# A change to a kernel

A Trainium2 kernel in raw Bass for eight cores. Each change is traced through the code before it is run; then its result is given, and at the end why.

## The inputs

From the reference program:

~~~python
kernel_name = 'mk_seq_preln_d1_jaxref_1024_4da2b6'
~~~

The reference program's inputs, by name, type and shape, before any split over the cores:

~~~text
L0_attn_hidden_states: float32 [8, 2048, 1024]
L0_attn_Wq: float32 [1024, 1024]
L0_attn_bq: float32 [1024]
L0_attn_Wk: float32 [1024, 1024]
L0_attn_bk: float32 [1024]
L0_attn_Wv: float32 [1024, 1024]
L0_attn_bv: float32 [1024]
L0_attn_Wo: float32 [1024, 1024]
L0_attn_bo: float32 [1024]
L0_ffn_wqkv: float32 [2, 1024, 1536]
L0_ffn_q_scale: float32 [2, 64]
L0_ffn_k_scale: float32 [2, 64]
L0_ffn_wo: float32 [2, 512, 1024]
L0_ffn_ln_g: float32 [2, 1024]
L0_ffn_ln_b: float32 [2, 1024]
L0_ffn_w1: float32 [2, 1024, 5460]
L0_ffn_b1: float32 [2, 5460]
L0_ffn_w2: float32 [2, 2730, 1024]
L0_ffn_b2: float32 [2, 1024]
~~~

## The kernel

This version passes the check below. Parts that the changes do not touch are left out, as marked.

~~~python
import contextlib
import numpy as np
import ml_dtypes
import concourse.bass as bass
import concourse.mybir as mybir
from concourse.bass_utils import run_bass_kernel_spmd
F32 = mybir.dt.float32
BF16 = mybir.dt.bfloat16
AF = mybir.ActivationFunctionType
ALU = mybir.AluOpType
AX = mybir.AxisListType
BF = ml_dtypes.bfloat16
N = 2048
DM = 1024
NT = 16
DC = 8
HID = 2730
NU = 22
# ... lines 19 to 42 left out
def _inner_xpos_tables():
# ... lines 44 to 50 left out
    scale = base[None, :] ** power[:, None]
    scale = np.concatenate([scale, scale], -1)
    return (np.cos(freqs) * scale, np.sin(freqs) * scale,
            np.cos(freqs) / scale, np.sin(freqs) / scale)
# ... lines 55 to 134 left out
    def up(self, *key, by=1):
        self.count += by
        self.table[key] = self.count
        return self.handle, by
    def at(self, *key):
        return self.handle, self.table[key] if self.known else 1
# ... lines 141 to 151 left out
def build_program(values, known):
# ... lines 153 to 170 left out
    dw = {nm: nc.dram_tensor(nm, list(sh), F32, kind="ExternalInput").ap()
# ... lines 172 to 177 left out
    def sem(name):
        return Sem(stack.enter_context(nc.semaphore(name)), values.setdefault(name, {}), known)
    def ring(name, n):
        return [sem(f"{name}{i}") for i in range(n)]
    with stack:
        SC = [PSUM("SC0", [128, 1024], F32), PSUM("SC1", [128, 1024], F32)]
        CX = PSUM("CX", [128, 1024], F32)
        FL = PSUM("FL", [128, 1024], F32)
        BANK = [t[:, h * 512:(h + 1) * 512] for t in (SC[0], SC[1], CX, FL) for h in range(2)]
        mats = SB("mats", [128, 640], BF16); matsf = SB("matsf", [128, 256], F32)
        idb, R_OT, R_IT, hsum, mean = [mats[:, i * 128:(i + 1) * 128] for i in range(5)]
        idf, swap = matsf[:, 0:128], matsf[:, 128:256]
# ... lines 190 to 199 left out
        nmean = SB("nmean", [128, 2], F32); nmr = SB("nmr", [128, 2], F32); lnv = SB("lnv", [128, 2], F32); rstd = SB("rstd", [128, 2], F32)
# ... lines 201 to 204 left out
        va = SB("va", [128, NT, 8, 3, 64], BF16, outer)
# ... lines 206 to 208 left out
        hT = SB("hT", [128, DC, N], BF16, outer)
# ... lines 210 to 223 left out
        ctxT = SB("ctxT", [128, DC, N], BF16, outer)
        wvo = SB("wvo", [128, DC, 1024], BF16, outer)
        h0 = SB("h0", [128, 1024], F32, outer)
        fourth = contextlib.ExitStack()
        h0s = [h0, SB("h0b", [128, 1024], F32, fourth)]
# ... lines 229 to 240 left out
        xfT = SB("xfT", [128, DC, 2052], F32, inner)
        xb = SB("xb", [128, DC, 2052], BF16, inner)
# ... lines 243 to 254 left out
        wvi = SB("wvi", [128, DC, 512], BF16, wvi_st)
# ... lines 256 to 258 left out
        hn = SB("hn", [128, DC, 1024], BF16, inner)
# ... lines 260 to 266 left out
        vi = SB("vi", [128, 4, NT, 3, 64], BF16, vst)
# ... lines 268 to 297 left out
        XS = [ctxT.bitcast(F32)[:, i, :] for i in range(8)]
        HT = lambda c, t0, w: hT[:, c, t0:t0 + w]
        XB = lambda c, t0, w: xb[:, c, t0 + (c < 4):t0 + (c < 4) + w]
        XF = lambda c, t0, w: xfT[:, c, t0 + (c < 4):t0 + (c < 4) + w]
        cst = sem("const_loaded"); idl = sem("idb_loaded"); ini = sem("memset_done"); vones = sem("va_ones")
        x_ld = ring("x_loaded", 8)
        bst = sem("row_stats"); rlv = sem("row_lnvar"); rrs = sem("row_rstd"); h_rdy = sem("h_ready")
        h_tp = sem("h_transposed"); hT_ev = sem("hT_evicted")
        wv_ld = ring("wv_loaded", 8); v_mm = sem("v_mm"); v_ev = sem("v_evicted")
        bvr = sem("bv_loaded")
# ... lines 308 to 311 left out
        def sp_ln1(e):
# ... lines 313 to 330 left out
            for t in range(8, NT):
                sp_x_tile(e, t)
        V_ORDER = ([(t, 0) for t in range(4)] + [(t, 1) for t in range(4)]
                   + [(t, h) for t in range(4, NT) for h in range(2)])
        V_STEP = {th: n for n, th in enumerate(V_ORDER)}
        def dve_row_stats(e, ph, t, src):
            if t >= 2:
                e.wait_ge(*h_rdy.at(t - 2) if ph == 0 else h0_rdy.at(t - 2))
            for i in range(2):
                e.bn_stats(bns[:, t % 2, i * 6:(i + 1) * 6],
                           src[:, i * 512:(i + 1) * 512]).then_inc(*bst.up(ph, t, i))
            e.wait_ge(*bst.at(ph, t, 1))
            e.bn_aggr(bnm[:, t % 2, :], bns[:, t % 2, :]).then_inc(*bst.up(ph, t))
            e.wait_ge(*bst.at(ph, t))
            e.tensor_scalar(nmean[:, t % 2:t % 2 + 1], bnm[:, t % 2, 0:1], -1.0, None, ALU.mult,
                            ALU.bypass).then_inc(*bst.up(ph, t, "neg"))
        def act_row_rstd(e, ph, t):
            e.wait_ge(*bst.at(ph, t))
            e.activation(lnv[:, t % 2:t % 2 + 1], bnm[:, t % 2, 1:2], AF.Ln,
                         bias=eps5).then_inc(*rlv.up(ph, t))
            e.wait_ge(*rlv.at(ph, t))
            i = t % 2
            e.activation(rstd[:, i:i + 1], lnv[:, i:i + 1], AF.Exp, scale=-0.5).then_inc(*rrs.up(ph, t))
            e.wait_ge(*bst.at(ph, t, "neg"))
            e.wait_ge(*rrs.at(ph, t))
            e.activation(nmr[:, i:i + 1], rstd[:, i:i + 1], AF.Identity,
                         scale=nmean[:, i:i + 1]).then_inc(*rrs.up(ph, t, "mean"))
            e.wait_ge(*rrs.at(ph, t, "mean"))
        def dve_ln1(e):
# ... lines 360 to 363 left out
            for t in range(NT + 5):
                if t < NT:
                    e.wait_ge(*x_ld[t % 8].at(t))
                    dve_row_stats(e, 0, t, XS[t % 8])
                s, r = divmod(t - 6, 4)
                for j in (2 * s, 2 * s + 1):
                    if r == 0 and 0 <= s < 4:
                        dve_qk_raw(e, 0, j)
                    elif r == 1 and 0 <= s < 4:
                        dve_qk_sin(e, 0, j)
                    elif r == 2 and 0 <= s < 4:
                        dve_qk_max(e, 0, j)
                if 5 <= t < NT + 5:
# ... lines 377 to 381 left out
        def dve_v_evict(e, n):
# ... lines 383 to 385 left out
            e.tensor_tensor(va[:, t, :, 2 * h, :], pairs(BANK[n % 4]), pairs(b_rep[:, h * 512:(h + 1) * 512]),
                            ALU.add).then_inc(*v_ev.up(n))
        def act_ln1(e):
# ... lines 389 to 391 left out
            for t in range(NT + 1):
                if t < NT:
                    i = t % 2
                    act_row_rstd(e, 0, t)
                    if t >= 2:
                        e.wait_ge(*h_tp.at(t - 2))
                    e.activation(h1[i], XS[t % 8], AF.Identity, bias=nmr[:, i:i + 1],
                                 scale=rstd[:, i:i + 1]).then_inc(*h_rdy.up(t))
                if t >= 1:
                    e.wait_ge(*h_tp.at(t - 1))
                    e.copy(hT[:, :, (t - 1) * 128:t * 128],
                           TP1[(t - 1) % 2].rearrange("p (c n) -> p c n", c=DC)).then_inc(*hT_ev.up(t - 1))
            act_bound(e, 0)
        TP1 = [BANK[4].bitcast(BF16), BANK[5].bitcast(BF16)]
        def pool_ln1(e):
            for h in range(2):
                for c in range(0, DC, 2):
                    e.dma_start(wvo[:, c:c + 2, h * 512:(h + 1) * 512],
# ... lines 410 to 423 left out
            for c in range(DC):
                if c == 0:
                    e.wait_ge(*v_mm.at(2 * NT - 1))
                e.dma_start(wvo[:, c, :], dw["wo_r"][c]).then_inc(*wo_ld.up(c, by=16))
        def pe_v(e, n):
# ... lines 429 to 432 left out
            for c in range(DC):
                if t == 0 and c % 2 == 0:
                    e.wait_ge(*wv_ld[4 * h + c // 2].at("wv"))
                i = e.matmul(BANK[n % 4], HT(c, t * 128, 128), wvo[:, c, h * 512:(h + 1) * 512],
                             start=c == 0, stop=c == 7)
            i.then_inc(*v_mm.up(n))
        def pe_ln1(e):
            e.wait_ge(*idl.at("idb"))
            for t in range(NT + 4):
                s, r = divmod(t - 4, 4)
# ... lines 443 to 445 left out
                if t < NT:
# ... lines 447 to 449 left out
                    for c in range(DC):
# ... lines 451 to 453 left out
                if 3 <= t < NT + 3:
                    pe_v(e, 2 * t - 6)
                    pe_v(e, 2 * t - 5)
                if 0 <= s < 4:
                    for j in (2 * s, 2 * s + 1):
                        if r == 0:
                            pe_qk_proj(e, 0, j, 0, 8)
                        elif r == 1:
# ... lines 462 to 464 left out
        qk_mm = sem("qk_mm"); qk_raw = sem("qk_raw"); qk_rot = sem("qk_rot"); qk_sin = sem("qk_sin")
        qk_sq = sem("qk_squared"); qk_nrm = sem("qk_norm"); qk_max = sem("qk_max"); qk_out = sem("qk_out")
        bd_q = sem("bound_qk"); bd_p = sem("bound_prod"); bd_sw = sem("bound_swap")
        bd_m = sem("bound_max"); bd_l = sem("bound_ln"); bd_e = sem("bound_exp"); bd_n = sem("bound_neg")
        wo_ld = sem("wo_loaded")
        FLB = [FL[:, 0:512], FL[:, 512:1024]]
# ... lines 471 to 477 left out
        def pe_qk_proj(e, g, j, c0, c1):
            s, i = divmod(j, 2)
            if c0 == 0:
# ... lines 481 to 484 left out
                elif g >= 1:
                    e.wait_ge(*qk_max.at(g - 1, j + 6))
                    e.wait_ge(*bd_m.at(g - 1))
                if g == 0:
                    e.wait_ge(*hT_ev.at(4 * s + 3))
            for c in range(c0, c1):
# ... lines 491 to 494 left out
        def dve_qk_raw(e, g, j):
            s, i = divmod(j, 2)
# ... lines 497 to 500 left out
            e.tensor_scalar(qraw[i], FLB[i], b, None, ALU.add, ALU.bypass).then_inc(*qk_raw.up(g, j, 0))
            if j >= 2:
                e.wait_ge(*qk_out.at(g, j - 2))
            elif g >= 1:
                e.wait_ge(*qk_out.at(g - 1, j + 6))
            e.scalar_tensor_tensor(t1[i], FLB[i], b, cosO[:, s * 512:(s + 1) * 512], ALU.add,
# ... lines 507 to 510 left out
        def dve_qk_sin(e, g, j):
            s, i = divmod(j, 2)
# ... lines 513 to 515 left out
        def pool_qk_square(e, g, j):
# ... lines 517 to 520 left out
            elif g >= 1:
                e.wait_ge(*qk_nrm.at(g - 1, j + 6))
            e.tensor_tensor(sq[i], qraw[i], qraw[i], ALU.mult).then_inc(*qk_sq.up(g, j))
        def pool_qk_sum(e, g, j):
            s, i = divmod(j, 2)
            e.wait_ge(*qk_sin.at(g, j))
            if g >= 2 and j == 0:
                e.wait_ge(*sc_mm.at(g - 2, 63))
            e.tensor_tensor((qT, kT)[i][g % 2][:, s * 512:(s + 1) * 512], t1[i], t2[i],
                            ALU.add).then_inc(*qk_out.up(g, j))
        def pe_qk_norm(e, g, j):
            e.wait_ge(*qk_sin.at(g, j))
            e.wait_ge(*qk_sq.at(g, j))
            e.matmul(FLB[j % 2], hsum, sq[j % 2], start=True, stop=True).then_inc(*qk_nrm.up(g, j))
        def dve_qk_max(e, g, j):
            s, i = divmod(j, 2)
            e.wait_ge(*qk_nrm.at(g, j))
            if g >= 1 and j == 0:
                e.wait_ge(*bd_q.at(g - 1))
            e.tensor_reduce(qmax[:, 4 * i + s:4 * i + s + 1], FLB[i], AX.X,
                            ALU.max).then_inc(*qk_max.up(g, j))
        def dve_bound(e, g):
            e.wait_ge(*qk_max.at(g, 7))
            if g >= 1:
                e.wait_ge(*bd_p.at(g - 1))
            e.tensor_reduce(qk2, qmax.rearrange("p (i s) -> p i s", i=2), AX.X,
                            ALU.max).then_inc(*bd_q.up(g))
            e.wait_ge(*bd_q.at(g))
            if g >= 1:
                e.wait_ge(*bd_n.at(g - 1))
            e.tensor_tensor(pmax[:, 0:1], qk2[:, 0:1], qk2[:, 1:2], ALU.mult).then_inc(*bd_p.up(g))
            e.wait_ge(*bd_sw.at(g))
            e.tensor_tensor(pmax[:, 1:2], pmax[:, 0:1], FL[:, 0:1], ALU.max).then_inc(*bd_m.up(g))
            e.wait_ge(*bd_e.at(g))
            if g >= 2:
                e.wait_ge(*ex.at(g - 2, 63))
            e.tensor_scalar(negB[:, g % 2:g % 2 + 1], pmax[:, 3:4], -1.0, None, ALU.mult,
                            ALU.bypass).then_inc(*bd_n.up(g))
        def pe_bound(e, g):
            e.wait_ge(*bd_p.at(g))
            e.matmul(FL[:, 0:1], swap, pmax[:, 0:1], start=True, stop=True).then_inc(*bd_sw.up(g))
        def act_bound(e, g):
            e.wait_ge(*bd_m.at(g))
            e.activation(pmax[:, 2:3], pmax[:, 1:2], AF.Ln).then_inc(*bd_l.up(g))
            e.wait_ge(*bd_l.at(g))
            e.activation(pmax[:, 3:4], pmax[:, 2:3], AF.Exp, bias=ln125, scale=0.5).then_inc(*bd_e.up(g))
        sc_mm = sem("scores"); ex = sem("exp"); cx_mm = sem("ctx_mm"); cx_ev = sem("ctx_evicted")
        dn_a = sem("den_a_moved"); dn_b = sem("den_b_moved"); dn_r = sem("den_recip"); cx_out = sem("ctx_out")
        def pe_score(e, g, n):
            s, kc = divmod(n, 16)
            if g >= 1 or n >= 2:
                e.wait_ge(*ex.at(*(g, n - 2) if n >= 2 else (g - 1, n + 62)))
            if n == 0:
                e.wait_ge(*qk_out.at(g, 7))
            for h in range(2):
                p = slice(64 * h, 64 * h + 64)
                m = e.matmul(SC[n % 2][:, h * 512:(h + 1) * 512], kT[g % 2][p, kc * 128:(kc + 1) * 128],
                             qT[g % 2][p, s * 512:(s + 1) * 512], start=True, stop=True)
            m.then_inc(*sc_mm.up(g, n))
        def v_ones(v, t, g, h):
            return v[:, t, g, h:h + 2, :].rearrange("p a d -> p (a d)")
        def pe_ctx(e, g, n):
            s, kc = divmod(n, 16)
            e.wait_ge(*ex.at(g, n))
            for h in range(2):
                if kc == 0 and (g or s):
                    e.wait_ge(*cx_ev.at(*((g, s - 1) if s else (g - 1, 3)), h))
                m = e.matmul(CX[:, h * 512:(h + 1) * 512], v_ones(va, kc, g, h),
                             E[n % 4][:, h * 512:(h + 1) * 512], start=kc == 0, stop=kc == 15)
            if kc == 15:
                m.then_inc(*cx_mm.up(g, s))
        def pe_outer(e):
            e.wait_ge(*v_ev.at(2 * NT - 1))
            e.wait_ge(*vones.at("ones"))
            for g in range(DC):
                for n in range(64):
                    pe_score(e, g, n)
                    if g + 1 < DC:
                        j, r = divmod(n, 7)
                        if r == 2 and j >= 1 and j <= 8:
                            pe_qk_rot(e, g + 1, j - 1)
                        if r == 4 and j >= 1 and j <= 8:
                            pe_qk_norm(e, g + 1, j - 1)
                        if j < 8:
                            c0 = r + 1 if r else 0
# ... lines 606 to 611 stand in the diff
                        if n >= d:
                            pe_ctx(e, g, n - d)
                        elif g >= 1:
                            pe_ctx(e, g - 1, n - d + 64)
            for n in (61, 62, 63):
                pe_ctx(e, 7, n)
        def act_exp(e, g, n):
            if n == 0:
                e.wait_ge(*bd_n.at(g))
            e.wait_ge(*sc_mm.at(g, n))
            e.activation(E[n % 4], SC[n % 2], AF.Exp, bias=negB[:, g % 2:g % 2 + 1],
                         scale=0.125).then_inc(*ex.up(g, n))
        def act_outer(e):
# ... lines 625 to 630 stand in the diff
            before = (g, s - 1) if s else (g - 1, 3) if g else None
            if before:
                e.wait_ge(*dn_r.at(*before, 3))
            e.wait_ge(*cx_ev.at(g, s, 0))
            e.dma_start(lden[0:64, :], CA[64:128, :]).then_inc(*dn_a.up(g, s, by=16))
            e.wait_ge(*cx_ev.at(g, s, 1))
            e.dma_start(lden[64:128, :], CB[0:64, :]).then_inc(*dn_b.up(g, s, by=16))
        def dve_ctx_evict(e, g, s):
            e.wait_ge(*cx_mm.at(g, s))
            if g or s:
                e.wait_ge(*cx_out.at(*(g, s - 1, 1) if s else (g - 1, 3, 1)))
            e.tensor_copy(CA, CX[:, 0:512]).then_inc(*cx_ev.up(g, s, 0))
            e.tensor_copy(CB, CX[:, 512:1024]).then_inc(*cx_ev.up(g, s, 1))
        def dve_ctx_recip(e, g, s, part):
            e.wait_ge(*dn_a.at(g, s))
            e.wait_ge(*dn_b.at(g, s))
            c = slice(part * 128, (part + 1) * 128)
            e.reciprocal(rden[:, c], lden[:, c]).then_inc(*dn_r.up(g, s, part))
        def dve_ctx_scale(e, g, s):
            e.wait_ge(*dn_r.at(g, s, 3))
            for h, c in ((0, CA), (1, CB)):
                p = slice(64 * h, 64 * h + 64)
                e.tensor_tensor(ctxT[p, g, s * 512:(s + 1) * 512], c[p, :], rden[p, :],
                                ALU.mult).then_inc(*cx_out.up(g, s, h))
        def dve_outer(e):
            for g in range(DC):
                for n in range(64):
                    if n % 16 == 2 and (g or n >= 16):
                        dve_ctx_evict(e, *(g, n // 16 - 1) if n >= 16 else (g - 1, 3))
                    if g + 1 < DC:
                        j, r = divmod(n, 7)
                        if r == 0 and j >= 1 and j <= 8:
                            dve_qk_raw(e, g + 1, j - 1)
                        if r == 2 and j >= 1 and j <= 8:
# ... lines 665 to 670 stand in the diff
                        dve_ctx_scale(e, *(g, n // 16 - 1) if n >= 16 else (g - 1, 3))
# ... lines 672 to 677 stand in the diff
        def pool_outer(e):
            for g in range(1, DC):
                for j in range(8):
                    pool_qk_square(e, g, j)
                    pool_qk_sum(e, g, j)
                if g + 3 < DC:
# ... lines 684 to 690 stand in the diff
                e.dma_start(sb, dconst[nm]).then_inc(*tab_ld.up(l, by=16))
        XT = xt + [xt3]
        def sp_x_again(e, t):
            if t >= 4:
                e.wait_ge(*x1_st[t % 4].at(t - 4))
                e.wait_ge(*h0_rdy.at(t - 4))
            e.dma_start(XT[t % 4], x_d[t * 128:(t + 1) * 128, :]).then_inc(*xo_ld[t % 4].up(t, by=16))
        def sp_oproj(e):
            e.wait_ge(*v_ev.at(2 * NT - 1))
            e.dma_start(b_rep, dw["bo_rep"]).then_inc(*bor.up("bo", by=16))
            for g in range(DC):
                for s in range(4):
                    sp_den(e, g, s)
                    if g == 7 and s == 0:
                        e.wait_ge(*qk_out.at(7, 7))
                        e.wait_ge(*qk_nrm.at(7, 7))
                        for t in range(4):
                            sp_x_again(e, t)
                        sp_tables(e, 0)
            for t in range(NT):
                if 4 <= t + 3 < NT:
                    sp_x_again(e, t + 3)
                e.wait_ge(*x1.at(t, 1))
                e.dma_start(x1s_d[t * 128:(t + 1) * 128, :], XT[t % 4]).then_inc(*x1_st[t % 4].up(t, by=16))
        def pool_x_bo(e, t):
            e.wait_ge(*xo_ld[t % 4].at(t))
            e.tensor_tensor(XT[t % 4], XT[t % 4], b_rep, ALU.add).then_inc(*xbo.up(t))
        def pool_oproj(e):
            e.wait_ge(*bor.at("bo"))
            for t in range(4):
                pool_x_bo(e, t)
            e.wait_ge(*cx_mm.at(7, 3))
            e.memset(xfT[:, :, 0:1], 0.0).then_inc(*col0.up("xf"))
            e.memset(xb[:, :, 0:1], 0.0).then_inc(*col0.up("xb"))
            pool_wvi(e, 0)
            e.wait_ge(*cx_out.at(7, 3, 1))
            for h in range(3):
                pool_wqi(e, 0, h)
            for t in range(1, NT + 3):
# ... lines 730 to 790 stand in the diff
        qi_mm = sem("qi_mm"); qi_raw = sem("qi_raw"); qi_rot = sem("qi_rot"); qi_sin = sem("qi_sin")
        qi_sq = sem("qi_squared"); qi_nrm = sem("qi_norm"); qi_ln = sem("qi_norm_ln")
        qi_rn = sem("qi_rnorm"); qi_sum = sem("qi_sum"); qi_out = sem("qi_out")
        nbi = sem("inner_bound")
        def dve_inner_bound(e):
            e.wait_ge(*cst.at("all"))
            e.tensor_scalar(qka, qks, -1.0, None, ALU.mult, ALU.bypass).then_inc(*nbi.up("neg"))
            e.wait_ge(*nbi.at("neg"))
            e.tensor_tensor(qka, qka, qks, ALU.max).then_inc(*nbi.up("abs"))
            e.wait_ge(*nbi.at("abs"))
            e.tensor_reduce(smax, qka.rearrange("p (a d) -> p a d", a=4), AX.X,
                            ALU.max).then_inc(*nbi.up("max"))
            e.wait_ge(*nbi.at("max"))
            e.scalar_tensor_tensor(negBi, smax[:, 0:4:2], -8.0, smax[:, 1:4:2], ALU.mult,
                                   ALU.mult).then_inc(*nbi.up("all"))
        def pool_wvi(e, l):
            for c in range(DC):
                e.dma_start(wvi[:, c, :], dw["wv_i"][l, c]).then_inc(*wvi_ld.up(l, by=16))
        def pool_wqi(e, l, h):
            p, i = divmod(h, 2)
            if h >= 3:
                e.wait_ge(*qi_mm.at(l, (h - 3) // 2, 6 + (h - 3) % 2))
            slot = (8 * l + h) % 3
            e.dma_start(wqi[slot], dw["wqkv_qk"][l, 4 * i + p]).then_inc(*wqi_ld[slot].up(l, h, by=16))
        def pool_woi(e, l):
            e.wait_ge(*si_mm.at(l, 53))
            for p in range(4):
                e.dma_start(woi[:, p, :], dw["wo_i"][l, p]).then_inc(*woi_ld.up(l, by=16))
        def pe_vi(e, l, t):
            if l == 0:
                if t == 0:
                    e.wait_ge(*x1.at(NT - 1, 1))
                e.wait_ge(*xb_rdy.at(t))
            elif t == 0:
                e.wait_ge(*w2_xb.at(l - 1, 0, 7, 1))
            elif t == 8:
                e.wait_ge(*w2_xb.at(l - 1, 1, 7, 1))
            if t >= 4:
                e.wait_ge(*(vi_evA, vi_evB)[t % 2].at(l, t - 4))
            for c in range(DC):
                if t == 0 and c == 0:
                    e.wait_ge(*wvi_ld.at(l))
                m = e.matmul(BANK[t % 4], XB(c, t * 128, 128), wvi[:, c, :], start=c == 0, stop=c == 7)
            m.then_inc(*vi_mm.up(l, t))
        def vi_parts(t):
            return vi[:, :, t, 0:3:2, :], BANK[t % 4].rearrange("p (h a d) -> p a h d", h=2, a=4)
        def dve_vi(e, l, t):
            e.wait_ge(*vi_mm.at(l, t))
            e.tensor_copy(*vi_parts(t)).then_inc(*vi_evA.up(l, t))
        def act_vi(e, l, t):
            e.wait_ge(*vi_mm.at(l, t))
            e.copy(*vi_parts(t)).then_inc(*vi_evB.up(l, t))
        def prev_pair(l, p, j):
            return (l, p, j - 2) if j >= 2 else (l, p - 1, j + 6) if p else (l - 1, 3, j + 6) if l else None
        def pe_qi_proj(e, l, p, j, c0, c1):
            s, i = divmod(j, 2)
            before = prev_pair(l, p, j)
            if c0 == 0:
# ... lines 849 to 855 stand in the diff
                    e.wait_ge(*xb_rdy.at(4 * s + 3))
                elif p == 0 and l == 1 and s >= 2:
                    e.wait_ge(*w2_xb.at(l - 1, 1, 7, 1))
                if before:
                    e.wait_ge(*qi_ln.at(*before))
                    e.wait_ge(*qi_sin.at(*before))
            for c in range(c0, c1):
                m = e.matmul(FLB[i], wqi[(8 * l + 2 * p + i) % 3][:, c * 128:(c + 1) * 128], XB(c, s * 512, 512),
                             start=c == 0, stop=c == 7)
            if c1 == 8:
                m.then_inc(*qi_mm.up(l, p, j))
        def dve_qi_raw(e, l, p, j):
            s, i = divmod(j, 2)
            before = prev_pair(l, p, j)
            e.wait_ge(*qi_mm.at(l, p, j))
            if before:
                e.wait_ge(*qi_sq.at(*before))
                e.wait_ge(*qi_out.at(*before))
            e.tensor_copy(qri[i], FLB[i]).then_inc(*qi_raw.up(l, p, j, 0))
            e.scalar_tensor_tensor(u1[i], FLB[i], (qs_sb, ks_sb)[i][:, l:l + 1],
                                   (cq8, ckb)[i][:, s * 512:(s + 1) * 512], ALU.mult,
                                   ALU.mult).then_inc(*qi_raw.up(l, p, j))
        def pe_qi_rot(e, l, p, j):
            e.wait_ge(*qi_raw.at(l, p, j))
            e.matmul(FLB[j % 2], R_IT, qri[j % 2], start=True, stop=True).then_inc(*qi_rot.up(l, p, j))
        def dve_qi_sin(e, l, p, j):
            s, i = divmod(j, 2)
            before = prev_pair(l, p, j)
            e.wait_ge(*qi_rot.at(l, p, j))
            if before:
                e.wait_ge(*qi_sum.at(*before))
            e.scalar_tensor_tensor(u2[i], FLB[i], (qsr_sb, ksr_sb)[i][:, l:l + 1],
                                   (sq8, skb)[i][:, s * 512:(s + 1) * 512], ALU.mult,
                                   ALU.mult).then_inc(*qi_sin.up(l, p, j))
        def dve_qi_square(e, l, p, j):
            before = prev_pair(l, p, j)
            e.wait_ge(*qi_raw.at(l, p, j, 0))
            if before:
                e.wait_ge(*qi_nrm.at(*before))
            e.tensor_tensor(sqi[j % 2], qri[j % 2], qri[j % 2], ALU.mult).then_inc(*qi_sq.up(l, p, j))
        def pe_qi_norm(e, l, p, j):
            e.wait_ge(*qi_sin.at(l, p, j))
            e.wait_ge(*qi_sq.at(l, p, j))
            e.matmul(FLB[j % 2], hsum, sqi[j % 2], start=True, stop=True).then_inc(*qi_nrm.up(l, p, j))
        def act_qi_rnorm(e, l, p, j):
            before = prev_pair(l, p, j)
            e.wait_ge(*qi_nrm.at(l, p, j))
            if before:
                e.wait_ge(*qi_out.at(*before))
            e.activation(rn[j % 2], FLB[j % 2], AF.Ln, bias=eps18).then_inc(*qi_ln.up(l, p, j))
            e.wait_ge(*qi_ln.at(l, p, j))
            e.activation(rn[j % 2], rn[j % 2], AF.Exp, scale=-0.5).then_inc(*qi_rn.up(l, p, j))
        def pool_qi_sum(e, l, p, j):
            e.wait_ge(*qi_sin.at(l, p, j))
            e.tensor_tensor(u1[j % 2], u1[j % 2], u2[j % 2], ALU.add).then_inc(*qi_sum.up(l, p, j))
        def dve_qi_out(e, l, p, j):
            s, i = divmod(j, 2)
            e.wait_ge(*qi_rn.at(l, p, j))
            e.wait_ge(*qi_sum.at(l, p, j))
            if p >= 2 and j == 0:
                e.wait_ge(*si_mm.at(l, 18 * (p - 1) - 1))
            e.tensor_tensor((qi, ki)[i][p % 2][:, s * 512:(s + 1) * 512], u1[i], rn[i],
                            ALU.mult).then_inc(*qi_out.up(l, p, j))
        VI_STEPS = [(2 * i, 2 * i + 1) for i in range(6)] + [(12 + i,) for i in range(4)]
        def pe_vi_phase(e, l):
            for i, tiles in enumerate(VI_STEPS):
                if i >= 2:
                    pe_qi_norm(e, l, 0, i - 2)
                pe_vi(e, l, tiles[0])
                if i < 8:
                    pe_qi_proj(e, l, 0, i, 0, 8)
                for t in tiles[1:]:
                    pe_vi(e, l, t)
                if 1 <= i <= 8:
                    pe_qi_rot(e, l, 0, i - 1)
        def dve_vi_phase(e, l):
            if l == 0:
                for t in (12, 13, 14, 15):
                    e.wait_ge(*x1_st[t % 4].at(t))
            e.wait_ge(*tab_ld.at(l))
# ... lines 936 to 956 left out
        si_mm = sem("inner_scores"); ei = sem("inner_exp"); msk = sem("inner_masked")
        ci_mm = sem("inner_ctx_mm"); ci_ev = sem("inner_ctx_evicted"); di_l = sem("inner_den_ln")
        di_r = sem("inner_den_recip"); ci_out = sem("inner_ctx_out")
        wi_mm = sem("inner_wo_mm"); wi_add = sem("inner_wo_added"); wi_xb = sem("inner_wo_xb")
        wi_xa = sem("inner_wo_xb_act")
        def unit(M):
            p, m = divmod(M, 18)
# ... lines 964 to 972 left out
        def pe_iscore(e, l, M):
# ... lines 974 to 981 left out
            for kc, q0, n, col, w in parts:
                for h in range(2):
                    r = slice(64 * h, 64 * h + 64)
                    q = s * 512 + q0
                    i = e.matmul(SC[M % 2][:, h * 512 + col:h * 512 + col + n],
# ... lines 987 to 989 left out
        def act_iexp(e, l, M):
# ... lines 991 to 994 left out
            src = SC[M % 2].rearrange("p (h n) -> p h n", h=2)
            e.activation(exps(M)[:, :, 0:width], src[:, :, 0:width], AF.Exp,
                         bias=negBi[:, l:l + 1]).then_inc(*ei.up(l, M))
# ... lines 998 to 1008 left out
        def pe_ictx(e, l, M):
# ... lines 1010 to 1013 left out
            for k, (kc, q0, n, col, w) in enumerate(parts):
                first, final = m == FIRST_UNIT[s], m == LAST_UNIT[s] and k == len(parts) - 1
                for h in range(2):
                    e.matmul(CX[64 * h:64 * h + 64, q0:q0 + n], vi[:, p, kc, 2 * h, :],
                             exps(M)[:, h, col:col + n], start=first, stop=final)
                for h in range(2):
                    i = e.matmul(CX[64 * h:64 * h + 64, 512 + q0:512 + q0 + n], ones,
# ... lines 1021 to 1023 left out
        def dve_ictx_evict(e, l, p, s):
# ... lines 1025 to 1030 left out
            e.tensor_copy(CAi, CX[:, 0:512]).then_inc(*ci_ev.up(l, p, s, 0))
            e.tensor_copy(CBi, CX[:, 512:1024]).then_inc(*ci_ev.up(l, p, s))
        def act_irecip(e, l, p, s):
# ... lines 1034 to 1040 left out
            e.activation(rdi, rdi, AF.Exp, scale=-1.0).then_inc(*di_r.up(l, p, s))
# ... lines 1042 to 1051 left out
        def pe_iwo(e, l, s, c):
# ... lines 1053 to 1058 left out
            elif s or c >= 2:
# ... lines 1060 to 1064 left out
        def dve_iwo_add(e, l, s, c):
            e.wait_ge(*wi_mm.at(l, s, c))
            x = xfT[:, c, 1 + s * 512:1 + (s + 1) * 512]
            e.tensor_tensor(x, FLB[c % 2], x, ALU.add).then_inc(*wi_add.up(l, s, c))
        def pool_iwo_cast(e, l, s, c):
            e.wait_ge(*wi_add.at(l, s, c))
            sl = slice(1 + s * 512, 1 + (s + 1) * 512)
            e.tensor_copy(xb[:, c, sl], xfT[:, c, sl]).then_inc(*wi_xb.up(l, s, c))
        def act_iwo_cast(e, l, c):
            e.wait_ge(*wi_add.at(l, 1, c))
            e.copy(xb[:, c, 513:1025], xfT[:, c, 513:1025]).then_inc(*wi_xa.up(l, c))
        def pe_iattn(e, l):
            for M in range(72 + 3):
                if M < 72:
                    p, m = divmod(M, 18)
                    pe_iscore(e, l, M)
                    i, odd = divmod(m, 2)
# ... lines 1082 to 1098 left out
        def dve_iattn(e, l):
            for M in range(72):
                p, m = divmod(M, 18)
                i, odd = divmod(m, 2)
# ... lines 1103 to 1127 left out
        def act_iattn(e, l):
            for M in range(72):
                p, m = divmod(M, 18)
                i, odd = divmod(m, 2)
# ... lines 1132 to 1151 left out
        def pool_iattn(e, l):
            for M in range(72):
                p, m = divmod(M, 18)
                i, odd = divmod(m, 2)
# ... lines 1156 to 1169 left out
        ln_x2 = sem("ln_squared"); ln_sm = sem("ln_sums"); ln_sx = sem("ln_sum_x"); ln_mu = sem("ln_mean"); ln_ms = sem("ln_mean_sq")
        ln_vr = sem("ln_var"); ln_ln = sem("ln_var_ln"); ln_rs = sem("ln_rstd")
        ln_xc = sem("ln_centered"); ln_xd = sem("ln_centered_dve"); ln_xm = sem("ln_scaled"); hn_rdy = sem("hn_ready")
        def act_square(e, l, s, c):
# ... lines 1174 to 1176 left out
            elif l:
                e.wait_ge(*ln_sm.at(l - 1, 3))
            e.activation(x2[c], XF(c, s * 512, 512), AF.Square).then_inc(*ln_x2.up(l, s, c))
        def ln_bank(s):
            return FL if s in (0, 3) else CX
        def pe_ln_sums(e, l, s, part):
# ... lines 1183 to 1186 left out
            for c in range(DC):
# ... lines 1188 to 1194 left out
        def dve_ln_var(e, l, s):
# ... lines 1196 to 1202 left out
            e.scalar_tensor_tensor(rs[s % 2], ps[:, 512:1024], 1e-5, rs[s % 2], ALU.add,
# ... lines 1204 to 1209 left out
        def act_ln_rstd(e, l, s):
# ... lines 1211 to 1213 left out
            e.activation(rs[s % 2], rs[s % 2], AF.Exp, scale=-0.5).then_inc(*ln_rs.up(l, s))
# ... lines 1215 to 1244 left out
        def act_ln_out(e, l, ms, k):
# ... lines 1246 to 1249 left out
            e.activation(hn[:, c, (s % 2) * 512:(s % 2 + 1) * 512], ln_xcb(ms, k), AF.Identity,
                         bias=lnb_sb[:, l, c:c + 1], scale=lng_sb[:, l, c:c + 1]).then_inc(*hn_rdy.up(l, s, c))
        def pe_iwo_rest(e, l):
            for c in range(DC):
# ... lines 1254 to 1321 left out
        w1_ld = ring("w1_loaded", 5); f_a = sem("ffn_a"); f_g = sem("ffn_g"); f_gl = sem("ffn_gelu")
        f_h = sem("ffn_h"); w2_ld = ring("w2_loaded", 5); w2_mm = sem("ffn_out"); w2_add = sem("ffn_added")
        w2_xb = sem("ffn_xb"); w2_hd = sem("ffn_w2_half"); h2_z = sem("h2_zero")
# ... lines 1325 to 1332 left out
        def pool_w1(e, l, ms, k):
            u, i = divmod(k, 2)
            if ms == 0 and 5 <= k < 8:
                e.wait_ge(*si_mm.at(l, 71))
            elif ms == 0 and k >= 8 or ms and k >= 5:
                v, h = divmod(k - (8 if ms == 0 and k < 13 else 5), 2)
                e.wait_ge(*(f_a, f_g)[h].at(l, ms, v, 1))
            elif ms:
                e.wait_ge(*f_a.at(l, 0, NU - 1, 1))
            src = dw["w1l_t"][l, 0] if u == NU - 1 else dw[("w1a_t", "w1g_t")[i]][l, u]
            e.dma_start(w1[w1_slot(ms, k)], src).then_inc(*w1_sem(ms, k).up("w1", l, ms, k, by=16))
        def pool_w2(e, l, ms, k):
# ... lines 1345 to 1347 left out
            elif ms:
# ... lines 1349 to 1352 left out
            gq, hb = divmod(k, 2)
            e.dma_start(w2[slot], dw["w2_t"][l, gq][:, hb * 1408:(hb + 1) * 1408]).then_inc(
                *w2_ld[slot].up(l, ms, k, by=16))
        def pe_ffn_unit(e, l, ms, n):
            u, hf = FFN_ORDER[ms][n]
            for i, f in ((0, f_a), (1, f_g))[:1 if u == NU - 1 else 2]:
                k = 2 * u + i
                ps = SC[i][:, n % 2 * 512:(n % 2 + 1) * 512]
# ... lines 1361 to 1364 left out
                elif ms == 0:
                    e.wait_ge(*ei.at(l, 71))
                for c in range(DC):
# ... lines 1368 to 1372 left out
        def act_ffn_unit(e, l, ms, n):
            u, hf = FFN_ORDER[ms][n]
            b = slice(n % 2 * 512, (n % 2 + 1) * 512)
            if n >= 2:
                e.wait_ge(*f_h.at(l, ms, *FFN_ORDER[ms][n - 2]))
            if u < NU - 1:
                e.wait_ge(*f_g.at(l, ms, u, hf))
                e.activation(gg[n % 2], SC[1][:, b], AF.Gelu,
                             bias=b1g_sb[:, l, u:u + 1]).then_inc(*f_gl.up(l, ms, u, hf))
            else:
                e.wait_ge(*f_a.at(l, ms, u, hf))
                e.activation(gg[n % 2][0:64, :], SC[0][64:128, b], AF.Gelu,
                             bias=b1g_sb[64:128, l, u:u + 1]).then_inc(*f_gl.up(l, ms, u, hf))
        def dve_ffn_unit(e, l, ms, n):
            u, hf = FFN_ORDER[ms][n]
            b = slice(n % 2 * 512, (n % 2 + 1) * 512)
            e.wait_ge(*f_gl.at(l, ms, u, hf))
            e.wait_ge(*f_a.at(l, ms, u, hf))
            r = slice(0, 64 if u == NU - 1 else 128)
            if u == NU - 1:
                e.wait_ge(*h2_z.at(l))
            e.scalar_tensor_tensor(h2[r, u, hf * 512:(hf + 1) * 512], SC[0][r, b], b1a_sb[r, l, u:u + 1],
                                   gg[n % 2][r, :], ALU.add, ALU.mult).then_inc(*f_h.up(l, ms, u, hf))
        FIN_UNITS = tuple(range(4, 44, 5))
        xr = [xb.rearrange("p c n -> p (c n)").bitcast(F32)[:, t * 1024:(t + 1) * 1024] for t in range(8)]
        xr_ld, o_st = x_ld, xo_ld + x1_st
        f_tp = sem("out_transposed"); f_o = sem("out_added")
# ... lines 1400 to 1423 left out
        def pool_ffn_in(e, l, ms):
            if ms == 0:
                for k in range(8, W1_TILES):
# ... lines 1427 to 1429 left out
                    elif k < 24:
                        pool_iwo_cast(e, l, 3, k - 16)
                    elif k < 29:
                        pool_w2(e, l, ms, k - 24)
                    elif k == 29:
# ... lines 1435 to 1439 left out
        def w2_bank(gq, hf):
            return (CX, FL)[gq % 2][:, hf * 512:(hf + 1) * 512]
        def pe_ffn_out(e, l, ms):
            for gq in range(DC):
                if gq >= 2:
                    e.wait_ge(*w2_add.at(l, ms, gq - 2, 1))
                elif l and ms:
                    e.wait_ge(*f_o.at(6 + gq, 1))
                elif ms:
                    e.wait_ge(*w2_add.at(l, 0, gq + 6, 1))
                else:
                    e.wait_ge(*ln_vr.at(l, 3))
                for hb in range(2):
# ... lines 1453 to 1455 left out
                    for hf in range(2):
# ... lines 1457 to 1464 left out
                        elif hf == 1:
                            m.then_inc(*w2_hd.up(l, ms, k))
                w2_mm.up(l, ms, gq, by=0)
        def dve_ffn_out(e, l, ms):
            for gq in range(DC):
                for hf in range(2):
                    e.wait_ge(*w2_mm.at(l, ms, gq, hf))
                    n = 1 + ms * 1024 + hf * 512
                    x = xfT[:, gq, n:n + 512]
                    e.scalar_tensor_tensor(x, w2_bank(gq, hf), b2_sb[:, l, gq:gq + 1], x, ALU.add,
                                           ALU.add).then_inc(*w2_add.up(l, ms, gq, hf))
# ... lines 1476 to 1483 left out
        def pool_ffn_out(e, l, ms):
            for gq in range(DC):
                for hf in range(2):
                    if ms == 0:
                        pool_ln_center(e, l, 1, 2 * gq + hf)
                    if l == 0:
                        e.wait_ge(*w2_add.at(l, ms, gq, hf))
                        n = 1 + ms * 1024 + hf * 512
                        e.tensor_copy(xb[:, gq, n:n + 512],
                                      xfT[:, gq, n:n + 512]).then_inc(*w2_xb.up(l, ms, gq, hf))
# ... lines 1494 to 1505 left out
            elif l == 0:
# ... lines 1507 to 1509 left out
        def sp_xr(e, t):
            if t >= 8:
                e.wait_ge(*o_st[t % 8].at("out", t - 8))
            e.dma_start(xr[t % 8], x1s_d[t * 128:(t + 1) * 128, :]).then_inc(*xr_ld[t % 8].up("x1", t, by=16))
        def sp_final(e):
# ... lines 1515 to 1517 left out
            for t in range(NT):
# ... lines 1519 to 1523 left out
            for t in range(8, NT):
                e.wait_ge(*o_st[t % 8].at("out", t))
        def fin_bank(t):
            return (CX, FL)[t % 2] if t < 8 else (SC[0], SC[1], CX, FL)[t % 4]
        def pe_final_tile(e, t):
            if t == 0:
                e.wait_ge(*w2_add.at(1, 0, 7, 1))
            elif t == 8:
                e.wait_ge(*f_h.at(1, 1, NU - 1, 1))
                e.wait_ge(*w2_add.at(1, 1, 7, 1))
            if 2 <= t < 8:
                e.wait_ge(*f_o.at(t - 2, 1))
            elif t >= 12:
                e.wait_ge(*f_o.at(t - 4, 1))
            for c in range(DC):
                m = e.transpose(fin_bank(t)[:, c * 128:(c + 1) * 128],
                                xfT[:, c, 1 + t * 128:1 + (t + 1) * 128], idf)
            m.then_inc(*f_tp.up(t))
        def dve_final_tile(e, t):
            e.wait_ge(*xr_ld[t % 8].at("x1", t))
            e.wait_ge(*f_tp.at(t))
            for h in range(2):
                sl = slice(h * 512, (h + 1) * 512)
                e.tensor_tensor(xr[t % 8][:, sl], fin_bank(t)[:, sl], xr[t % 8][:, sl],
                                ALU.add).then_inc(*f_o.up(t, h))
        def pe_final(e):
            for t in range(8, NT):
                pe_final_tile(e, t)
        def dve_final(e):
            for t in range(8, NT):
                dve_final_tile(e, t)
        with nc.Block() as block:
# ... lines 1556 to 1569 left out
            def _(e):
# ... lines 1571 to 1573 left out
                dve_oproj(e)
# ... lines 1575 to 1637 left out
~~~

## The check

Each version is built for the chip and then run in the instruction-level simulator with its race detector on. The run must end, and the outputs must be finite and agree with the reference within bounds. A version can fail by a data race, a semaphore race, a deadlock, NaN or inf, wrong values, a read of memory that it has not written, or a refusal by the build. The simulator fills memory that was never written with NaN and refuses most reads of bytes that still belong to an earlier tile. The race detector takes semaphore waits and drains, with what follows from them, as order. Queue order serves between TensorE's matmuls and transposes, except in the row-tile case below; on another engine it does not order a compute instruction's write after an earlier compute instruction's read, whatever the distance. It also counts as data races, when nothing orders them, two engines on one PSUM bank and 32-partition quadrant, reads included; two matmuls from different row tiles of one tiling mode into one bank and quadrant; and two Pool instructions in which different Q7 cores both read or both write the same 16 partitions, the cores being counted from each operand's start partition. A wait on an engine's compute instruction covers its earlier compute instructions. Most reads of SBUF or PSUM bytes last written under another tensor's name are refused, padding included.

## Change 1, to the kernel above

~~~diff
--- before.py
+++ after.py
@@ -606,6 +606,8 @@
                             pe_qk_proj(e, g + 1, j, c0, r + 2)
                         if n == 63:
                             pe_bound(e, g + 1)
+                    elif n >= 32:
+                        pe_wo_part(e, n - 32)
                     r = n % 16
                     behind = (3, 2) if r == 1 else () if r == 2 else (3,)
                     for d in behind:
@@ -625,6 +627,8 @@
             for g in range(DC):
                 for n in range(64):
                     act_exp(e, g, n)
+                    if g == 7 and n == 52:
+                        act_h0(e, 0)
                 if g + 1 < DC:
                     act_bound(e, g + 1)
         def sp_den(e, g, s):
@@ -665,6 +669,8 @@
                             dve_qk_sin(e, g + 1, j - 1)
                         if r == 4 and j >= 1 and j <= 8:
                             dve_qk_max(e, g + 1, j - 1)
+                    elif n >= 36 and n % 4 == 0:
+                        dve_x1(e, *divmod(n // 4 - 9, 2))
                     if n % 16 in (6, 8, 10, 12) and (g or n >= 16):
                         dve_ctx_recip(e, *(g, n // 16 - 1) if n >= 16 else (g - 1, 3), n % 16 // 2 - 3)
                     if n % 16 == 13 and (g or n >= 16):
@@ -672,6 +678,7 @@
                 if g + 1 < DC:
                     dve_bound(e, g + 1)
             dve_ctx_evict(e, 7, 3)
+            dve_x1(e, 3, 1)
             for part in range(4):
                 dve_ctx_recip(e, 7, 3, part)
             dve_ctx_scale(e, 7, 3)
@@ -684,7 +691,7 @@
                     pool_wqk(e, g + 3)
         bor = sem("bo_loaded"); xbo = sem("x_plus_bo"); wo_mm = sem("wo_mm"); x1 = sem("x1_sum")
         x1_st = ring("x1_stored", 4); xo_ld = ring("x_again", 4); h0_rdy = sem("h0_ready"); h0_tp = sem("h0_transposed")
-        xf_ev = sem("xf_evicted"); xb_rdy = sem("xb_ready"); col0 = sem("col0_zero")
+        xf_ev = sem("xf_evicted"); xf_evd = sem("xf_evicted_dve"); xb_rdy = sem("xb_ready"); col0 = sem("col0_zero")
         tab_ld = sem("tables_loaded")
         def sp_tables(e, l):
             for sb, nm in ((cq8, "cq8"), (sq8, "sq8"), (ckb, "ckb"), (skb, "skb")):
@@ -730,61 +737,91 @@
                 if 4 <= t < NT:
                     pool_x_bo(e, t)
                 if t >= 3:
-                    e.wait_ge(*xf_ev.at(t - 3, 1))
+                    e.wait_ge(*xf_ev.at(t - 3))
+                    e.wait_ge(*xf_evd.at(t - 3))
                     n = 1 + (t - 3) * 128
                     e.tensor_copy(xb[:, :, n:n + 128], xfT[:, :, n:n + 128]).then_inc(*xb_rdy.up(t - 3))
+        def pe_wo_part(e, i):
+            t, r = divmod(i, 8)
+            h, c0 = divmod(2 * r, 8)
+            bank = FL[:, h * 512:(h + 1) * 512]
+            if c0 == 0:
+                if t:
+                    e.wait_ge(*x1.at(t - 1, h))
+                elif h == 0:
+                    e.wait_ge(*bd_m.at(7))
+                    e.wait_ge(*cx_out.at(7, 0, 1))
+                    e.wait_ge(*wo_ld.at(DC - 1))
+            for c in (c0, c0 + 1):
+                m = e.matmul(bank, ctxT[:, c, t * 128:(t + 1) * 128],
+                             wvo[:, c, h * 512:(h + 1) * 512], start=c == 0, stop=c == 7)
+            if c0 == 6:
+                m.then_inc(*wo_mm.up(t, h))
         def pe_oproj(e):
-            for t in range(NT + 2):
+            for t in range(4, NT + 4):
                 if t < NT:
                     for h in range(2):
-                        if t >= 2:
+                        if t >= 6:
                             e.wait_ge(*x1.at(t - 2, h))
                         if t % 4 == 0 and h == 0:
                             e.wait_ge(*cx_out.at(7, t // 4, 1))
                         for c in range(DC):
-                            if t == 0 and h == 0:
-                                e.wait_ge(*wo_ld.at(DC - 1))
                             m = e.matmul(SC[t % 2][:, h * 512:(h + 1) * 512], ctxT[:, c, t * 128:(t + 1) * 128],
                                          wvo[:, c, h * 512:(h + 1) * 512], start=c == 0, stop=c == 7)
                         m.then_inc(*wo_mm.up(t, h))
-                if t >= 2:
-                    e.wait_ge(*h0_rdy.at(t - 2))
-                    if t >= 4:
-                        e.wait_ge(*xf_ev.at(t - 4, 1))
-                    elif t == 2:
-                        e.wait_ge(*cx_ev.at(7, 3, 1))
-                    for c in range(DC):
-                        m = e.transpose((CX, FL)[t % 2][:, c * 128:(c + 1) * 128],
-                                        h0s[t % 2][:, c * 128:(c + 1) * 128], idf)
-                    m.then_inc(*h0_tp.up(t - 2))
-        def dve_oproj(e):
-            for t in range(NT):
+                u = t - 4
+                e.wait_ge(*h0_rdy.at(u))
+                if u >= 2:
+                    e.wait_ge(*xf_ev.at(u - 2))
+                    e.wait_ge(*xf_evd.at(u - 2))
+                elif u == 1:
+                    e.wait_ge(*x1.at(3, 1))
+                else:
+                    e.wait_ge(*cx_ev.at(7, 3, 1))
+                for c in range(DC):
+                    m = e.transpose((CX, FL)[u % 2][:, c * 128:(c + 1) * 128],
+                                    h0s[u % 2][:, c * 128:(c + 1) * 128], idf)
+                m.then_inc(*h0_tp.up(u))
+        def dve_x1(e, t, h):
+            if h == 0:
                 e.wait_ge(*xbo.at(t))
-                for h in range(2):
-                    e.wait_ge(*wo_mm.at(t, h))
-                    sl = slice(h * 512, (h + 1) * 512)
-                    e.tensor_tensor(XT[t % 4][:, sl], SC[t % 2][:, sl], XT[t % 4][:, sl],
-                                    ALU.add).then_inc(*x1.up(t, h))
+            e.wait_ge(*wo_mm.at(t, h))
+            sl = slice(h * 512, (h + 1) * 512)
+            src = FL if t < 4 else SC[t % 2]
+            e.tensor_tensor(XT[t % 4][:, sl], src[:, sl], XT[t % 4][:, sl], ALU.add).then_inc(*x1.up(t, h))
+            if h and t != 3:
                 e.wait_ge(*x1.at(t, 1))
                 dve_row_stats(e, 1, t, XT[t % 4])
+        def xf_part(t, i):
+            n = 1 + t * 128
+            return (xfT[:, 4 * i:4 * i + 4, n:n + 128],
+                    (CX, FL)[t % 2][:, i * 512:(i + 1) * 512].rearrange("p (c n) -> p c n", c=4))
+        def dve_xf(e, t):
+            e.wait_ge(*h0_tp.at(t))
+            e.tensor_copy(*xf_part(t, 1)).then_inc(*xf_evd.up(t))
+        def dve_oproj(e):
+            dve_row_stats(e, 1, 3, XT[3])
+            for t in range(4, NT + 4):
+                if t < NT:
+                    dve_x1(e, t, 0)
+                    dve_x1(e, t, 1)
+                dve_xf(e, t - 4)
+        def act_h0(e, t):
+            i = t % 2
+            act_row_rstd(e, 1, t)
+            if t == 1:
+                e.wait_ge(*cx_out.at(7, 3, 1))
+            if t >= 2:
+                e.wait_ge(*h0_tp.at(t - 2))
+            e.activation(h0s[i], XT[t % 4], AF.Identity, bias=nmr[:, i:i + 1],
+                         scale=rstd[:, i:i + 1]).then_inc(*h0_rdy.up(t))
         def act_oproj(e):
-            for t in range(NT + 2):
+            for t in range(1, NT + 2):
                 if t < NT:
-                    i = t % 2
-                    act_row_rstd(e, 1, t)
-                    if t == 1:
-                        e.wait_ge(*cx_out.at(7, 3, 1))
-                    if t >= 2:
-                        e.wait_ge(*h0_tp.at(t - 2))
-                    e.activation(h0s[i], XT[t % 4], AF.Identity, bias=nmr[:, i:i + 1],
-                                 scale=rstd[:, i:i + 1]).then_inc(*h0_rdy.up(t))
+                    act_h0(e, t)
                 if t >= 2:
                     e.wait_ge(*h0_tp.at(t - 2))
-                    for i in range(2):
-                        n = 1 + (t - 2) * 128
-                        e.copy(xfT[:, 4 * i:4 * i + 4, n:n + 128],
-                               (CX, FL)[t % 2][:, i * 512:(i + 1) * 512].rearrange(
-                                   "p (c n) -> p c n", c=4)).then_inc(*xf_ev.up(t - 2, i))
+                    e.copy(*xf_part(t - 2, 0)).then_inc(*xf_ev.up(t - 2))
         wvi_ld = sem("wvi_loaded"); wqi_ld = ring("wqi_loaded", 3)
         woi_ld = sem("woi_loaded")
         vi_mm = sem("vi_mm"); vi_evA = sem("vi_evicted_a"); vi_evB = sem("vi_evicted_b")
@@ -849,7 +886,9 @@
                 if j < 2:
                     e.wait_ge(*wqi_ld[(8 * l + j % 2 + 2 * p) % 3].at(l, 2 * p + i))
                     if p == 0:
-                        e.wait_ge(*(w2_add.at(l - 1, 1, 7, 1) if l else xf_ev.at(NT - 1, 1)))
+                        e.wait_ge(*(w2_add.at(l - 1, 1, 7, 1) if l else xf_ev.at(NT - 1)))
+                        if l == 0:
+                            e.wait_ge(*xf_evd.at(NT - 1))
                 if j < 2 and p == 0 and l == 0:
                     e.wait_ge(*xb_rdy.at(3))
                 elif p == 0 and l == 0:
~~~

### Trace

1. The hunks in order.
 - `pe_outer`: at g = 7, n = 32..63, adds `pe_wo_part(e, n - 32)` (FL banks, ctxT, wvo, wo_mm).
 - `act_outer`: adds `act_h0(e, 0)` after `act_exp(7, 52)` (rstd, nmr, h0, h0_rdy).
 - `dve_outer`: at g = 7, n = 36, 40, ..., 60, adds `dve_x1`; `dve_x1(e, 3, 1)` follows the last evict.
 - Semaphores: adds `xf_evd`; `xf_ev` loses its half key.
 - `pool_oproj`: the cast of tile t-3 waits on both `xf_ev` and `xf_evd`.
 - `pe_oproj`: now runs t = 4..19, projecting tile t and transposing tile t-4.
 - `dve_oproj`: stats of tile 3, then tiles 4..15, with half of each xfT eviction (`dve_xf`).
 - `act_oproj`: starts at t = 1 and evicts only half 0.
 - `pe_qi_proj`: waits on both evictions of tile 15.

2. `pe_wo_part` indices. i = 0 gives t = 0, h = 0, c0 = 0; i = 3 gives c0 = 6 and increments wo_mm(0,0) at n = 35; i = 4 gives h = 1, c0 = 0; i = 31 gives t = 3, h = 1, c0 = 6 at n = 63. Is FL free at i = 0? `e.wait_ge(*bd_m.at(7))` follows the DVE reads of FL[:,0:1] and of both FLB halves (`dve_qk_max`). From t = 1 on, `x1.at(t - 1, h)` releases each bank. Is ctxT ready? Columns 0..511 of all eight chunks are finished by `cx_out.at(7, 0, 1)`, which DVE produces at n = 29. The weights are covered by wo_ld.

3. DVE pairing at g = 7. n = 36 gives divmod(0,2) = (0,0), n = 40 (0,1), n = 48 (1,1), n = 56 (2,1), n = 60 (3,0). The matmuls complete at PE n = 35, 39, 47, 55, 59, each one step before. PE n = 60 waits for x1(2,1) from DVE n = 56. That step's row stats wait for h0_rdy(0), which ACT gives after exp 52; ACT needs bst(1,0), from DVE n = 40. No cycle arises here. xbo(0..3) comes from Pool's `for t in range(4)`, before Pool's wait on cx_mm(7,3). The x loads are issued by SP after sp_den(7,0), and `sp_tables` holds no wait.

4. Does `dve_row_stats(e, 1, 3, XT[3])`, which has lost the `x1.at(3, 1)` wait, read XT[3] unordered? Between the two, `dve_ctx_scale(e, 7, 3)` waits on `dn_r.at(7, 3, 3)`, a DVE instruction issued after x1(3,1). A wait on an engine's compute instruction covers its earlier compute instructions, so both halves are complete.

5. SC reuse at the start of `pe_oproj`: t = 4 writes SC[0] and t = 5 writes SC[1] with no x1 wait. `pe_ctx` for 62 and 63 has already waited on ex(7,62) and ex(7,63), the last readers. At t = 6 the wait is x1(4,h). Transposes: u = 0 into CX waits on cx_ev(7,3,1); u = 1 into FL waits on x1(3,1), the last FL reader. From u = 2 both evictions are awaited.

6. The half evictions: `xf_part(t, 0)` reads bank half 0 on ACT and `xf_part(t, 1)` reads half 1 on DVE. Each half is 512 fp32 = one 2 KiB bank, so the two engines touch different banks. The output regions are chunks 0..3 and 4..7 of xfT, which are disjoint.

7. The new wait in Pool, with the loop run by hand. Before the loop, Pool issues xbo 0..3, the memsets and the weight loads. `for t in range(1, NT + 3)`: t = 1 and t = 2 do nothing. At t = 3, `if 4 <= t < NT` is false and `if t >= 3` holds, so Pool waits `xf_ev.at(0)`, then `xf_evd.at(0)`. Only at t = 4 does it reach `pool_x_bo(e, 4)`, the sole producer of xbo(4).

8. Who produces xf_evd(0)? Only `dve_xf(e, 0)`. DVE in `dve_oproj`: the stats of tile 3, then t = 4 calls `dve_x1(e, 4, 0)`, `dve_x1(e, 4, 1)`, and after those `dve_xf(e, 0)`. `dve_x1` with h == 0 begins `e.wait_ge(*xbo.at(t))`, here xbo(4), count 5.

9. Can xbo reach 5 another way? `xbo.up` stands only in `pool_x_bo`, by 1 per tile. The calls before the loop are for 0..3, leaving the count at 4. Pool stands at t = 3 ahead of the fifth. So DVE waits for xbo = 5, which Pool issues only after xf_evd = 1, which DVE issues only after xbo = 5. The cycle is closed by program order on two queues, whatever the timing.

10. Did the version before have the same loop? Its Pool wait was `xf_ev.at(t - 3, 1)`, an ACT copy that needed only h0_tp(0). PE made h0_tp(0) at its t = 2 from h0_rdy(0), with no need for tile 4, so the cycle is new. Do both engines actually get there? DVE's stats of tile 3 need h0_rdy(1): ACT gives it after cx_out(7,3,1), which precedes `dve_oproj`. xf_ev(0) also comes: h0_tp(0) needs h0_rdy(0) and cx_ev(7,3,1), and `act_h0(2)` needs bst(1,2), from DVE n = 56, and h0_tp(0). So Pool passes xf_ev(0) and stops at xf_evd(0).

11. Remaining places. The `pe_qi_proj` wait on xf_ev(15) and xf_evd(15) covers both halves. ACT's `rstd` and `nmr` slots for t = 2 follow bst(1,2), issued after DVE waited h0_rdy(0). `h0s[1]` still waits on cx_out(7,3,1) before tile 1. Nothing there fails earlier.

12. Weighing: the steps before `dve_oproj` show no race. The Pool–DVE cycle over xbo(4) and xf_evd(0) is certain on every schedule and is met at the first tile of the new loop. The forecast is that the run stops there with PE, ACT and SP waiting behind it.

Verdict before the run: it deadlocks (chance of passing: 3 in 100).

### Result

The version deadlocked.

~~~text
DeadlockException: Deadlock detected!
simulate(): machine quiescent with 5 timeline(s) still parked — deadlock:
  Core 0: DVE waits for PL, PL waits for DVE.
  Core 0: DVE is stuck at I-15052 (EventSemaphore, just before kernel.py:791): x_plus_bo (Sem162) is 4 and must be >= 5. PL I-21217 (TensorTensor, kernel.py:724) would add 1, but comes 3 instructions after I-21214, where PL is stuck; 11 more instructions would add to it.
  Core 0: PL is stuck at I-21214 (EventSemaphore, just before kernel.py:743): xf_evicted_dve (Sem176) is 0 and must be >= 1. DVE I-15066 (TensorCopy, kernel.py:801) would add 1, but comes 14 instructions after I-15052, where DVE is stuck; 15 more instructions would add to it.
  Core 0: PE is stuck at I-4745 (EventSemaphore, just before kernel.py:769): x1_sum (Sem164) is 8 and must be >= 9. DVE I-15054 (TensorTensor, kernel.py:791) would add 1, but comes 2 instructions after I-15052, where DVE is stuck; 23 more instructions would add to it.
  Core 0: ACT is stuck at I-18942 (EventSemaphore, just before kernel.py:349): row_stats (Sem112) is 80 and must be >= 83. DVE I-15059 (BNStats, kernel.py:340) would add 1, but comes 7 instructions after I-15052, where DVE is stuck; 47 more instructions would add to it.
  Core 0: SP is stuck at I-22818 (EventSemaphore, just before kernel.py:721): x1_sum (Sem164) is 8 and must be >= 10. DVE I-15054 (TensorTensor, kernel.py:791) would add 1, but comes 2 instructions after I-15052, where DVE is stuck; 23 more instructions would add to it.
~~~

## Trying a fix

Steps 7 to 9 found this fault. Step 8's wait is DVE's stop at x_plus_bo 4, needing 5; step 7's is PL's stop at xf_evicted_dve 0, needing 1. Issuing each `pool_x_bo` one iteration earlier supplies that fifth count and keeps the split eviction.

~~~diff
--- before.py
+++ after.py
@@ -735,6 +735,6 @@
                 pool_wqi(e, 0, h)
             for t in range(1, NT + 3):
-                if 4 <= t < NT:
-                    pool_x_bo(e, t)
+                if 3 <= t < NT - 1:
+                    pool_x_bo(e, t + 1)
                 if t >= 3:
                     e.wait_ge(*xf_ev.at(t - 3))
~~~

At t = 3 Pool issues xbo(4) before waiting for xf_evd(0); thereafter xbo(t) needs only evictions up to t-5, which DVE issued in its previous iteration. Calls still cover tiles 4 to 15 once. The earlier x_again load needs the store and h0_rdy four tiles back, both already reachable. No buffer is added. The remaining risk is a race or an aliasing refusal that the deadlock hid. Chance of passing: 88 in 100.

The patched version passed the check.

The pass bears out that, with DVE's order as it is, tile 4's add must not stand behind DVE's half of tile 0's eviction; it settles nothing on a chip, where the patched version was not run. The patch cures the fault and keeps the split eviction. Its price is an added order: the cast of tile t-3 now stands behind the add of tile t+1, whose load needs tile t-3's store. In the forecast, "which DVE issued" is true of half 1 only; ACT evicts half 0.

## Why change 1 failed

By the wait and issue order in the code, a wait whose only producer is queued behind a wait for the waiter's own later work can never be met. Before the change, Pool's wait ahead of tile 4's add was on ACT's eviction of tile 0, which did not stand behind tile 4's sum on DVE.

A chip would hang too (not run): the two queues form the cycle, and the Trainium skill's page on debugging hangs lists an unsatisfiable set of semaphore waits as a usual cause.

The trace in hindsight. The forecast before the first run was right, by the real cause; steps 7 to 9 decided it. Step 10's claim that "Pool passes xf_ev(0) and stops at xf_evd(0)" is also confirmed. Recounting finds one phrase of step 10 too narrow: it says the earlier version's ACT copy "needed only h0_tp(0)", but in ACT's queue that copy also stood behind `act_row_rstd(e, 1, 2)`, so it needed tile 2's stats as well. Those need nothing of tile 4, so the step's conclusion that the cycle is new stands. The patched version keeps the other hunks of change 1, and its pass supports the closures in steps 2 to 6 in the simulator, including the dropped `x1` wait before tile 3's stats; it settles nothing about the chip.

To carry over. When part of one engine's work moves to another and a third engine gains a wait on the new producer, run the first trips of both software-pipelined loops and check that the two waits do not each need something issued behind the other.
